# A change to a kernel

A Trainium2 kernel in Tile for eight cores. Each change is traced through the code before it is run; then its result is given, and at the end why.

## The inputs

From the reference program:

~~~python
kernel_name = 'mk_adaln_d1_jaxref_r8_90346e'
~~~

The reference program's inputs, by name, type and shape, before any split over the cores:

~~~text
L0_attn_hidden_states: bfloat16 [1, 1024, 256]
L0_attn_Wq: bfloat16 [256, 256]
L0_attn_Wk: bfloat16 [256, 64]
L0_attn_Wv: bfloat16 [256, 64]
L0_attn_Wo: bfloat16 [256, 256]
L0_ffn_gate_w: bfloat16 [60, 256]
L0_ffn_shared_gate_w: bfloat16 [1, 256]
L0_ffn_w13: bfloat16 [60, 352, 256]
L0_ffn_w2: bfloat16 [60, 256, 176]
L0_ffn_se_gate_up_w: bfloat16 [1408, 256]
L0_ffn_se_down_w: bfloat16 [256, 704]
L0_c: bfloat16 [1, 256]
L0_wmod: bfloat16 [256, 1536]
~~~

## The kernel

This version passes the check below.

~~~python
import numpy as np
import ml_dtypes
import concourse.bass as bass
from concourse import mybir
AF = mybir.ActivationFunctionType
ALU = mybir.AluOpType
AX = mybir.AxisListType
BF = mybir.dt.bfloat16
F32 = mybir.dt.float32
I32 = mybir.dt.int32
GROUPS = [list(range(8))]
CAP = 24
NV = 64
SAFE = 336400.0
def input_shard_spec():
    ranks = ("core_a", "core_b", "hbm")
    return {"L0_attn_hidden_states": (None, ranks, None)}
def _consts():
    ident = np.eye(128, dtype=np.float32)
    tri = np.triu(np.ones((128, 128), np.float32), 1)
    p = np.arange(128)
    sel = (p[:, None] == 32 * (p[None, :] // 32) + 16).astype(np.float32)
    row = (p % 32 == 16).astype(np.float32)
    return np.concatenate([ident, tri, sel[:, ::32], 1 - row[:, None], row[:, None]], axis=1).astype(ml_dtypes.bfloat16)
def _rope():
    inv = 1.0 / 10000.0 ** (np.arange(0, 8, 2, dtype=np.float32) / np.float32(8))
    f = np.arange(1024, dtype=np.float32)[:, None] * inv[None, :].astype(np.float32)
    c = np.repeat(np.cos(f), 2, axis=1)
    s = np.repeat(np.sin(f), 2, axis=1)
    s[:, 0::2] *= -1.0
    return np.concatenate([c, s], axis=1).astype(np.float32)
def kernel(tc, ins, outs):
    nc = tc.nc
    x_d = ins["L0_attn_hidden_states"]
    out_d = outs[0]
    wq_d, wk_d, wv_d, wo_d = (ins["L0_attn_W" + n] for n in "qkvo")
    gw_d, sgw_d = ins["L0_ffn_gate_w"], ins["L0_ffn_shared_gate_w"]
    w13_d, w2_d = ins["L0_ffn_w13"], ins["L0_ffn_w2"]
    seg_d, sed_d = ins["L0_ffn_se_gate_up_w"], ins["L0_ffn_se_down_w"]
    c_d, wm_d = ins["L0_c"], ins["L0_wmod"]
    pid_sp = nc.sync.partition_id()
    pid_pl = nc.gpsimd.partition_id()
    cst_d = nc.inline_tensor(_consts(), name="cst")
    rope_d = nc.inline_tensor(_rope(), name="ropetab")
    with (
        tc.sbuf_pool(name="w", bufs=1) as wp,
        tc.sbuf_pool(name="p2", bufs=3) as p2,
        tc.sbuf_pool(name="p4", bufs=4) as p4,
        tc.psum_pool(name="big", bufs=2) as pbig,
        tc.psum_pool(name="acc", bufs=2) as pacc,
        tc.psum_pool(name="tr", bufs=2) as ptr,
        tc.manual_schedule(engines={mybir.EngineType.PE, mybir.EngineType.Activation, mybir.EngineType.DVE, mybir.EngineType.Pool, mybir.EngineType.SP}),
    ):
        def T(shape, dt, name):
            return wp.tile(shape, dt, name=name)
        def BIG():
            return pbig.tile([128, 2, 512], F32, name="big", tag="big")
        def ACC():
            return pacc.tile([128, 512], F32, name="acc", tag="acc")
        def TRB():
            return ptr.tile([128, 8, 128], BF, name="trb", tag="tr")
        def TRF():
            return ptr.tile([128, 512], F32, name="trf", tag="tr")
        x = T([128, 256], BF, "x")
        cT = T([128, 2], BF, "cT")
        wm = T([128, 2, 512], BF, "wm")
        wm2 = T([128, 2, 1024], BF, "wm2")
        cst = T([128, 262], BF, "cst")
        wkv = T([128, 2, 160], BF, "wkv")
        rope = T([128, 16], F32, "rope")
        wq = T([128, 2, 384], BF, "wq")
        w13n = T([128, 8, 3, 256], BF, "w13n")
        wo = T([128, 4, 256], BF, "wo")
        wog = T([128, 4, 256], BF, "wog")
        gwn = T([128, 256], BF, "gwn")
        gwn_zero = T([128, 256], BF, "gwn_zero")
        w2n = T([128, 2, 8, 176], BF, "w2n")
        segn = T([128, 11, 256], BF, "segn")
        sedn = T([128, 2, 704], BF, "sedn")
        ident, tri = cst[:, 0:128], cst[:, 128:256]
        e0 = nc.s_assert_within(pid_sp * 8 - (pid_sp // 7) * 4, 0, 52, skip_runtime_bounds_check_because="rank is at most 7: 56 - 4")
        ex = bass.ds(e0, 8)
        wm_v = wm_d[:, :].rearrange("(k p) n -> p k n", p=128)
        nc.sync.dma_start(out=x[:], in_=x_d[0])
        nc.scalar.dma_start(out=cT[:], in_=c_d[0].rearrange("(k p) -> p k", p=128))
        nc.sync.dma_start(out=cst[:], in_=cst_d[:, :])
        nc.sync.dma_start(out=wm[:], in_=wm_v[:, :, 0:512])
        nc.sync.dma_start(out=wkv[:, :, 0:64], in_=wk_d[:, :].rearrange("(k p) n -> p k n", p=128))
        nc.sync.dma_start(out=wkv[:, :, 64:128], in_=wv_d[:, :].rearrange("(k p) n -> p k n", p=128))
        nc.sync.dma_start(out=wq[:, :, 0:256], in_=wq_d[:, :].rearrange("(k p) n -> p k n", p=128))
        nc.sync.dma_start(out=wm2[:], in_=wm_v[:, :, 512:1536])
        nc.sync.dma_start(out=rope[:], in_=rope_d[bass.ds(pid_sp * 128, 128), :])
        nc.sync.dma_start(out=w13n[:, :, 0, :], in_=w13_d[ex, 0:128, :].rearrange("e r k -> r e k"))
        nc.sync.dma_start(out=w13n[:, :, 1, :], in_=w13_d[ex, 176:304, :].rearrange("e r k -> r e k"))
        zst = T([128, 128], BF, "zst")
        zmv = T([128, 512], BF, "zmv")
        nc.vector.memset(zst[:], 0.0)
        nc.vector.memset(zmv[:], 0.0)
        wps = ACC()
        for _ in range(8):
            nc.tensor.matmul(wps[:], zst[:], zmv[:], start=True, stop=True)
        warm = T([128, 1], F32, "warm")
        nc.vector.memset(warm[:], 0.0)
        nc.scalar.activation(out=warm[:], in_=warm[:], func=AF.Exp)
        mhalf = T([128, 1], F32, "mhalf")
        nc.vector.memset(mhalf[:], -0.5)
        phalf = T([128, 1], F32, "phalf")
        nc.vector.memset(phalf[:], 0.5)
        kpad = T([128, 4, 32], BF, "kpad")
        nc.vector.memset(kpad[:, :, 31:32], 1.0)
        vmine = T([128, 4, 32], BF, "vmine")
        nc.vector.memset(vmine[:, :, 16:32], 0.0)
        nc.vector.memset(vmine[:, :, 16:17], 1.0)
        qpad = T([128, 4, 4, 32], BF, "qpad")
        nc.vector.memset(qpad[:, :, :, 31:32], 0.0)
        e70 = T([128, 1], F32, "e70")
        nc.vector.memset(e70[:], 70.0)
        ones = T([128, 32], BF, "ones")
        nc.vector.memset(ones[:], 1.0)
        kTm = T([128, 130], BF, "kTm")
        nc.vector.memset(kTm[:, 129:130], 0.0)
        nc.vector.memset(w13n[:, :, 2, :], 0.0)
        nc.gpsimd.memset(wo[:], 0.0)
        nc.gpsimd.memset(gwn_zero[:], 0.0)
        lgb = T([128, 65], F32, "lgb")
        ones32 = T([128, 128], F32, "ones32")
        nc.gpsimd.memset(lgb, 0.0)
        nc.gpsimd.memset(lgb[:, 56:60], -1e30)
        nc.gpsimd.memset(ones32[:], 1.0)
        wk_s = wkv[:, :, 0:64].rearrange("p k (g d) -> p k g d", g=4)
        wk_o = wkv[:, :, 128:160].rearrange("p k (g d) -> p k g d", g=4)
        wq_s = wq[:, :, 0:256].rearrange("p k (h d) -> p k h d", h=16)
        wq_o = wq[:, :, 256:384].rearrange("p k (h d) -> p k h d", h=16)
        identf = T([128, 128], F32, "identf")
        rowm = T([128, 6], F32, "rowm")
        ce = T([128, 2], F32, "ce")
        nc.scalar.activation(out=ce[:], in_=cT[:], func=AF.Exp, scale=-1.0)
        def layernorm_stats(src, name, mid=None):
            st = T([128, 6], F32, name + "st")
            nc.vector.bn_stats(st[:], src)
            if mid:
                mid()
            mv = T([128, 2], F32, name + "mv")
            nc.vector.bn_aggr(mv[:], st[:])
            ve = T([128, 1], F32, name + "ve")
            nc.vector.tensor_scalar(ve[:], mv[:, 1:2], 1e-5, None, op0=ALU.add)
            rstd = T([128, 1], F32, name + "rs")
            nc.gpsimd.tensor_tensor(rstd[:], ve[:], mhalf[:, 0:1], op=ALU.pow)
            return mv, rstd
        def normalize(src, mv, rstd, name):
            xn = T([128, 256], F32, name + "xn")
            nc.vector.tensor_scalar(xn[:], src, mv[:, 0:1], rstd[:], op0=ALU.subtract, op1=ALU.mult)
            return xn
        mvA, rstdA = layernorm_stats(x[:], "l1")
        nc.gpsimd.tensor_copy(identf[:], ident)
        nc.gpsimd.tensor_copy(rowm[:], cst[:, 256:262])
        for k in range(2):
            nc.gpsimd.tensor_copy(wk_o[:, k, :, 0:8:2], wk_s[:, k, :, 1:8:2])
            nc.gpsimd.tensor_copy(wk_o[:, k, :, 1:8:2], wk_s[:, k, :, 0:8:2])
        for k in range(2):
            nc.gpsimd.tensor_copy(wq_o[:, k, :, 0:8:2], wq_s[:, k, :, 1:8:2])
            nc.gpsimd.tensor_copy(wq_o[:, k, :, 1:8:2], wq_s[:, k, :, 0:8:2])
        nc.vector.tensor_scalar(ce[:], ce[:], 1.0, None, op0=ALU.add)
        cr = T([128, 2], F32, "cr")
        nc.vector.reciprocal(cr[:], ce[:])
        sc32 = T([128, 2], F32, "sc32")
        nc.vector.tensor_tensor(sc32[:], cr[:], cT[:], op=ALU.mult)
        sc = T([128, 2, 2], BF, "sc")
        nc.vector.tensor_copy(sc[:, 0, :], sc32[:])
        nc.vector.tensor_tensor(sc[:, 1, :], sc32[:], sc[:, 0, :], op=ALU.subtract)
        xnA = normalize(x[:], mvA, rstdA, "l1")
        def mod_cols(w, cols):
            ps = TRF()
            for i, c0 in enumerate(cols):
                for n in range(4):
                    nc.tensor.matmul(ps[:, i:i + 1], w[:, n % 2, c0:c0 + 128], sc[:, n // 2, n % 2:n % 2 + 1], start=(n == 0), stop=(n == 3))
            return ps
        modA = T([128, 4], F32, "modA")
        psm = mod_cols(wm, [0, 128, 256, 384])
        nc.vector.tensor_copy(modA[:, 0:2], psm[:, 0:2])
        nc.vector.tensor_scalar(modA[:, 2:4], psm[:, 2:4], 1.0, None, op0=ALU.add)
        def transpose_mod(xn, mod, name, after=None):
            hh = T([128, 2, 128], BF, name + "hi")
            h32 = T([128, 2, 128], F32, name + "f")
            hl = T([128, 2, 128], BF, name + "lo")
            pss = [TRF(), TRF()]
            for k in range(2):
                nc.tensor.transpose(pss[k][:, 0:128], xn[:, 128 * k:128 * k + 128], identf[:])
            if after:
                after()
            nc.vector.tensor_scalar(h32[:, 0, :], pss[0][:, 0:128], mod[:, 2:3], mod[:, 0:1], op0=ALU.mult, op1=ALU.add)
            nc.scalar.activation(out=h32[:, 1, :], in_=pss[1][:, 0:128], func=AF.Identity, scale=mod[:, 3:4], bias=mod[:, 1:2])
            nc.vector.tensor_copy(hh[:, 0], h32[:, 0])
            nc.vector.tensor_tensor(hl[:, 0], h32[:, 0], hh[:, 0], op=ALU.subtract)
            nc.vector.tensor_copy(hh[:, 1], h32[:, 1])
            nc.vector.tensor_tensor(hl[:, 1], h32[:, 1], hh[:, 1], op=ALU.subtract)
            return hh, hl
        hT, hTl = transpose_mod(xnA, modA, "h1")
        pkv = TRF()
        seq = [(hT, 0), (hT, 1), (hTl, 0), (hTl, 1)]
        for n, (h_, k) in enumerate(seq):
            nc.tensor.matmul(pkv[:, 0:160], h_[:, k, :], wkv[:, k, :], start=(n == 0), stop=(n == 3))
        pq = ACC()
        for n, (h_, k) in enumerate(seq):
            nc.tensor.matmul(pq[:, 0:384], h_[:, k, :], wq[:, k, :], start=(n == 0), stop=(n == 3))
        C, S_ = rope[:, 0:8], rope[:, 8:16]
        pk = pkv[:, 0:64].rearrange("p (g d) -> p g d", g=4)
        pks = pkv[:, 128:160].rearrange("p (g d) -> p g d", g=4)
        kv32 = T([128, 160], F32, "kv32")
        k32 = kv32[:, 0:64].rearrange("p (g d) -> p g d", g=4)
        k32s = kv32[:, 128:160].rearrange("p (g d) -> p g d", g=4)
        kt1 = T([128, 4, 8], F32, "kt1")
        kt2 = T([128, 4, 8], F32, "kt2")
        ksq = T([128, 4, 16], F32, "ksq")
        nc.vector.tensor_copy(kv32[:], pkv[:, 0:160])
        nc.scalar.activation(out=ksq[:], in_=k32, func=AF.Square)
        nc.scalar.copy(out=kpad[:, :, 8:16], in_=k32[:, :, 8:16])
        nc.scalar.copy(out=kpad[:, :, 24:31], in_=k32[:, :, 8:15])
        nc.vector.tensor_tensor(kt1[:], k32[:, :, 0:8], C[:, None, :].broadcast_to([128, 4, 8]), op=ALU.mult)
        nc.vector.tensor_tensor(kt2[:], k32s, S_[:, None, :].broadcast_to([128, 4, 8]), op=ALU.mult)
        nc.vector.tensor_tensor(kpad[:, :, 0:8], kt1[:], kt2[:], op=ALU.add)
        nc.vector.tensor_copy(kpad[:, :, 17:24], kpad[:, :, 1:8])
        with nc.allow_low_precision("norm bound"):
            nc.vector.tensor_reduce(kpad[:, :, 16:17], ksq[:], axis=AX.X, op=ALU.add)
        psk = TRB()
        nc.tensor.transpose(psk[:, 0, :], kpad[:].rearrange("p g d -> p (g d)"), ident)
        km1 = T([128, 1], F32, "km1")
        nc.vector.reduce_max(km1[:], psk[:, 0, :], axis=AX.X)
        nc.vector.tensor_scalar(kTm[:, 0:128], psk[:, 0, :], rowm[:, 4:5], None, op0=ALU.mult)
        nc.vector.tensor_scalar(kTm[:, 128:129], km1[:], rowm[:, 5:6], None, op0=ALU.mult)
        nc.scalar.copy(out=vmine[:, :, 0:16], in_=kv32[:, 64:128].rearrange("p (g d) -> p g d", g=4))
        kT = T([128, 8, 130], BF, "kT")
        vA = T([128, 8, 4, 32], BF, "vA")
        vAf, vmf = vA[:].rearrange("p r g d -> p r (g d)"), vmine[:].rearrange("p g d -> p (g d)")
        with tc.collective(replica_groups=GROUPS, shared_outs=[kT[:]], sems=1, stream="k") as cc:
            inc = cc.remote_dma_broadcast_einops(kT[:], kTm[:], remote_sem=cc.sems[0], repeat="R p f -> S p R f")
            cc.wait_inc(cc.sems[0], inc, acquire=[kT[:]])
        with tc.collective(replica_groups=GROUPS, shared_outs=[vAf], sems=1, stream="v") as cc:
            inc = cc.remote_dma_broadcast_einops(vAf, vmf, remote_sem=cc.sems[0], repeat="R p f -> S p R f")
            cc.wait_inc(cc.sems[0], inc, acquire=[vAf])
        q32 = T([128, 4, 4, 16], F32, "q32")
        q32h = q32[:].rearrange("p g j d -> p (g j) d")
        pq16 = pq[:, 0:256].rearrange("p (h d) -> p h d", h=16)
        pqs = pq[:, 256:384].rearrange("p (h d) -> p h d", h=16)
        qpv = qpad[:].rearrange("p j g d -> p g j d")
        qt1 = T([128, 16, 8], F32, "qt1")
        qt2 = T([128, 16, 8], F32, "qt2")
        qsq = T([128, 16, 16], F32, "qsq")
        qn2 = T([128, 16], F32, "qn2")
        qn = T([128, 16], F32, "qn")
        nc.scalar.copy(out=q32h[:, :, 8:16], in_=pq16[:, :, 8:16])
        nc.scalar.activation(out=qsq[:].rearrange("p h d -> p (h d)"), in_=pq[:, 0:256], func=AF.Square)
        nc.vector.tensor_tensor(qt1[:], pq16[:, :, 0:8], C[:, None, :].broadcast_to([128, 16, 8]), op=ALU.mult)
        nc.vector.tensor_tensor(qt2[:], pqs, S_[:, None, :].broadcast_to([128, 16, 8]), op=ALU.mult)
        nc.vector.tensor_tensor(q32h[:, :, 0:8], qt1[:], qt2[:], op=ALU.add)
        nc.scalar.copy(out=qpv[:, :, :, 0:16], in_=q32[:])
        nc.vector.tensor_reduce(qn2[:], qsq[:], axis=AX.X, op=ALU.add)
        nc.vector.tensor_single_scalar(qn[:].bitcast(I32), qn2[:].bitcast(I32), 1, op=ALU.logical_shift_right)
        nc.vector.tensor_single_scalar(qn[:].bitcast(I32), qn[:].bitcast(I32), 0x1FBD1DF5, op=ALU.add)
        kmx = T([128, 1], F32, "kmx")
        kadd = T([128, 1], F32, "kadd")
        nc.vector.reduce_max(kmx[:], kT[:, :, 128], axis=AX.X)
        nc.vector.tensor_scalar(qpv[:, :, :, 16], qn[:].rearrange("p (g j) -> p g j", g=4), -1.0663, None, op0=ALU.mult)
        nc.vector.tensor_single_scalar(kadd[:].bitcast(I32), kmx[:].bitcast(I32), 1, op=ALU.logical_shift_right)
        nc.vector.tensor_tensor(qpv[:, :, :, 17:31], q32[:, :, :, 1:15], qpv[:, :, :, 1:15], op=ALU.subtract)
        nc.vector.tensor_single_scalar(kadd[:].bitcast(I32), kadd[:].bitcast(I32), 0x1FBD1DF5, op=ALU.add)
        w13T = T([128, 8, 2, 384], BF, "w13T")
        w2A = T([128, 8, 256], BF, "w2A")
        segT = T([128, 2, 11, 128], BF, "segT")
        sedT = T([128, 6, 256], BF, "sedT")
        g32 = T([128, 2, 65], F32, "g32")
        gwm = T([128, 2, 65], F32, "gwm")
        on_act = [True]
        def evac(dst, src):
            if on_act[0]:
                nc.scalar.copy(out=dst, in_=src)
            else:
                nc.vector.tensor_copy(dst, src)
        def fill_gu(i0):
            ps = TRB()
            for i in range(2):
                for k in range(2):
                    for b in range(2):
                        nc.tensor.transpose(ps[:, 4 * i + 2 * k + b, :], w13n[:, i0 + i, b, 128 * k:128 * k + 128], ident)
            evac(w13T[:, i0:i0 + 2, :, 0:256], ps[:].rearrange("p (i k b) c -> p i k (b c)", i=2, k=2))
        def fill_rem(i0, late=False):
            ps = pbig.tile([128, 2, 8, 128], BF, name="bigb", tag="big")[:, 0] if late else TRB()
            for i in range(4):
                for k in range(2):
                    nc.tensor.transpose(ps[:, 2 * i + k, :], w13n[:, i0 + i, 2, 128 * k:128 * k + 128], ident)
            evac(w13T[:, i0:i0 + 4, :, 256:384], ps[:].rearrange("p (i k) c -> p i k c", k=2))
        def fill_w2(dst, i0, defer=False):
            r, c = (128, 0) if dst is w2A else (48, 128)
            ps = pbig.tile([128, 2, 8, 128], BF, name="bigb", tag="big")[:, 0]
            for a in range(4):
                for hh in range(2):
                    nc.tensor.transpose(ps[0:r, 2 * a + hh, :], w2n[:, hh, i0 + a, c:c + r], ident)
            if defer:
                return ps
            if dst is w2B:
                evac(w2B[16 * i0:16 * i0 + 48, :, :].rearrange("p e h -> p (e h)"), ps[0:48].rearrange("p b c -> p (b c)"))
                return
            evac(dst[0:r, i0:i0 + 4, :].rearrange("p e h -> p (e h)"), ps[0:r].rearrange("p b c -> p (b c)"))
        def fill_seg(b0, b1, late=False):
            ps = pbig.tile([128, 2, 8, 128], BF, name="bigb", tag="big")[:, 0] if late else TRB()
            n = b1 - b0
            for k in range(2):
                for b in range(b0, b1):
                    nc.tensor.transpose(ps[:, n * k + b - b0, :], segn[:, b, 128 * k:128 * k + 128], ident)
            evac(segT[:, :, b0:b1, :], ps[:, 0:2 * n, :].rearrange("p (k b) c -> p k b c", k=2))
        def fill_sed(b0, b1):
            ps = pacc.tile([128, 8, 128], BF, name="accb", tag="acc")
            for b in range(b0, b1):
                n = 128 if b < 5 else 64
                for hh in range(2):
                    nc.tensor.transpose(ps[0:n, 2 * (b - b0) + hh, :], sedn[:, hh, 128 * b:128 * b + n], ident)
            return ps
        def evac_sed(b1, ps):
            if b1 == 6:
                evac(sedT[:, 4, :], ps[:, 0:2, :].rearrange("p b c -> p (b c)"))
                evac(sedT[0:64, 5, :], ps[0:64, 2:4, :].rearrange("p b c -> p (b c)"))
            else:
                evac(sedT[:, 0:4, :].rearrange("p b h -> p (b h)"), ps[:].rearrange("p b c -> p (b c)"))
        modB = T([128, 4], F32, "modB")
        gsg = T([128, 512], F32, "gsg")
        gmg = T([128, 512], F32, "gmg")
        grc = T([128, 256], F32, "grc")
        scB = T([128, 2, 2, 128], BF, "scB")
        gab = T([128, 2, 256], F32, "gab")
        ga, gb = gab[:, 0, :], gab[:, 1, :]
        def fill_mod():
            psm2 = mod_cols(wm2, [256, 384, 512, 640])
            nc.vector.tensor_copy(modB[:, 0:2], psm2[:, 0:2])
            nc.vector.tensor_scalar(modB[:, 2:4], psm2[:, 2:4], 1.0, None, op0=ALU.add)
        gps = []
        def gate_floor(n):
            g, sg, mg = gab[:, n, :], gsg[:, 256 * n:256 * n + 256], gmg[:, 256 * n:256 * n + 256]
            nc.gpsimd.tensor_scalar(sg, g, 0.0, 2.0, op0=ALU.is_ge, op1=ALU.mult)
            nc.gpsimd.tensor_scalar(sg, sg, -1.0, None, op0=ALU.add)
            nc.gpsimd.tensor_tensor(mg, g, sg, op=ALU.mult)
            nc.gpsimd.tensor_scalar(mg, mg, 0.25, None, op0=ALU.max)
            nc.gpsimd.tensor_tensor(g, mg, sg, op=ALU.mult)
        def fill_gates(h):
            if h == 0:
                gps.append(TRF())
            ps = gps[0]
            for n in range(4):
                nc.tensor.matmul(ps[:, 256 * h:256 * h + 256], scB[:, n // 2, n % 2, :], wm2[:, n % 2, 768 * h:768 * h + 256], start=(n == 0), stop=(n == 3))
            if h == 0:
                return
            gf_ = gab[:].rearrange("p n c -> p (n c)")
            nc.vector.tensor_copy(gf_, ps[:])
            gate_floor(0)
            nc.gpsimd.tensor_tensor(wog[:], wo[:], ga[:, None, :].broadcast_to([128, 4, 256]), op=ALU.mult)
        def gate_recip(n):
            c = slice(256 + 64 * n, 320 + 64 * n)
            nc.vector.reciprocal(grc[:, 64 * n:64 * n + 64], gmg[:, c])
        gcs = T([128, 65], F32, "gcs")
        gct = T([128, 65], F32, "gct")
        sbB = T([128, 2, 128], F32, "sbB")
        def fill_gw():
            ps = TRB()
            for k in range(2):
                nc.tensor.transpose(ps[:, k, :], gwn[:, 128 * k:128 * k + 128], ident)
            nc.vector.tensor_copy(g32[:], ps[:, 0:2, 0:65])
            for k in range(2):
                nc.gpsimd.tensor_scalar(gwm[:, k, :], g32[:, k, :], modB[:, 2 + k:3 + k], None, op0=ALU.mult)
            nc.gpsimd.tensor_copy(sbB[:], modB[:, 0:2, None].broadcast_to([128, 2, 128]))
        def fill_gate_consts(n):
            ps = TRF()
            for k in range(2):
                nc.tensor.matmul(ps[:, 0:65], sbB[:, k, :] if n else ones32[:], (g32 if n else gwm)[:, k, :], start=(k == 0), stop=(k == 1))
            if n:
                nc.vector.tensor_tensor(gct[:], ps[:, 0:65], lgb, op=ALU.add)
            else:
                nc.vector.tensor_copy(gcs[:], ps[:, 0:65])
        flag = T([1, 1], I32, "flag")
        qmx = T([128, 1], F32, "qmx")
        ksm = T([128, 1], F32, "ksm")
        def fill_flag_a():
            nc.vector.reduce_max(qmx[:], qn[:], axis=AX.X)
            nc.vector.reduce_sum(ksm[:], kTm[:, 0:128], axis=AX.X)
            nc.vector.tensor_tensor(ksm[:], ksm[:], ksm[:], op=ALU.mult)
        def fill_flag_b():
            ft = T([1, 4], F32, "ft")
            ps = TRF()
            for n, v in enumerate((qmx, kadd, ksm)):
                nc.tensor.transpose(ps[0:1, 128 * n:128 * n + 128], v[:], identf[:])
            nc.vector.reduce_max(ft[:, 0:2], ps[0:1, 0:256].rearrange("p (n t) -> p n t", n=2), axis=AX.X)
            nc.vector.reduce_sum(ft[:, 2:3], ps[0:1, 256:384], axis=AX.X)
            nc.gpsimd.tensor_tensor(ft[:, 0:2], ft[:, 0:2], ft[:, 0:2], op=ALU.mult)
            nc.gpsimd.tensor_scalar(ft[:, 1:2], ft[:, 1:2], 1.48, None, op0=ALU.mult)
            nc.gpsimd.tensor_scalar(ft[:, 2:3], ft[:, 2:3], 5.3 / 16384, None, op0=ALU.mult)
            nc.gpsimd.tensor_tensor(ft[:, 1:2], ft[:, 1:2], ft[:, 2:3], op=ALU.add)
            nc.gpsimd.tensor_tensor(ft[:, 0:1], ft[:, 0:1], ft[:, 1:2], op=ALU.mult)
            nc.gpsimd.tensor_scalar(flag[:], ft[:, 0:1], SAFE, None, op0=ALU.is_gt)
        def pre_warm(n, w=512):
            for _ in range(n):
                nc.tensor.matmul(wps[:, 0:w], zst[:], zmv[:, 0:w], start=True, stop=True)
        wps = ACC()
        pre_warm(4)
        psw = TRB()
        for i in range(2):
            for k in range(2):
                for b in range(2):
                    nc.tensor.transpose(psw[:, 4 * i + 2 * k + b, :], w13n[:, i, b, 128 * k:128 * k + 128], ident)
        pre_warm(1)
        psq0 = pbig.tile([128, 2, 8, 128], BF, name="bigb", tag="big")[:, 0]
        nc.tensor.transpose(psq0[:, 0, :], qpad[:, 0].rearrange("p g d -> p (g d)"), ident)
        qT0 = T([128, 128], BF, "qT0")
        nc.scalar.copy(out=qT0[:], in_=psq0[:, 0, :])
        psq = TRB()
        for j in range(1, 4):
            nc.tensor.transpose(psq[:, j, :], qpad[:, j].rearrange("p g d -> p (g d)"), ident)
        qT = T([128, 4, 128], BF, "qT")
        on_act[0] = False
        pre_warm(1, 256)
        kTf = T([128, 8, 128], BF, "kTf")
        for hf in range(2):
            nc.vector.tensor_scalar(kTf[:, 4 * hf:4 * hf + 4], kT[:, 4 * hf:4 * hf + 4, 0:128], kadd[:], None, op0=ALU.add)
        nc.vector.tensor_copy(qT[:, 1:4], psq[:, 1:4])
        evac(w13T[:, 0:2, :, 0:256], psw[:].rearrange("p (i k b) c -> p i k (b c)", i=2, k=2))
        nc.gpsimd.tensor_scalar(gwn[:], gwn_zero[:], kadd[:], 0.0, op0=ALU.mult, op1=ALU.mult)
        nc.sync.dma_start(out=gwn[0:56, :], in_=gw_d[0:56, :])
        nc.sync.dma_start(out=gwn[60:64, :], in_=gw_d[56:60, :])
        nc.sync.dma_start(out=gwn[64:65, :], in_=sgw_d[:, :])
        wo_v = wo_d[:, :].rearrange("(g j d) n -> g d j n", g=4, j=4)
        for g in range(4):
            nc.sync.dma_start(out=wo[32 * g:32 * g + 16, :, :], in_=wo_v[g])
        nc.sync.dma_start(out=segn[:, 0:5, :], in_=seg_d[0:640, :].rearrange("(b p) k -> p b k", p=128))
        nc.sync.dma_start(out=segn[:, 5:10, :], in_=seg_d[704:1344, :].rearrange("(b p) k -> p b k", p=128))
        nc.sync.dma_start(out=segn[0:64, 10, :], in_=seg_d[640:704, :])
        nc.sync.dma_start(out=segn[64:128, 10, :], in_=seg_d[1344:1408, :])
        nc.sync.dma_start(out=w13n[0:48, :, 2, :], in_=w13_d[ex, 128:176, :].rearrange("e r k -> r e k"))
        nc.sync.dma_start(out=w13n[64:112, :, 2, :], in_=w13_d[ex, 304:352, :].rearrange("e r k -> r e k"))
        nc.sync.dma_start(out=sedn[:], in_=sed_d[:, :].rearrange("(k p) f -> p k f", p=128))
        for hh in range(2):
            nc.sync.dma_start(out=w2n[:, hh], in_=w2_d[ex, 128 * hh:128 * hh + 128, :].rearrange("e h i -> h e i"))
        hA = [T([128, 2, 256], BF, "hA%d" % p) for p in range(4)]
        hB = [T([128, 2, 192], BF, "hB%d" % p) for p in range(4)]
        w2B = T([128, 4, 256], BF, "w2B")
        iota_i = T([128, CAP * NV], I32, "iota_i")
        iota1 = T([128, CAP, NV], BF, "iota1")
        nc.gpsimd.tensor_copy(scB[:].rearrange("p n k c -> p (n k) c"), sc[:].rearrange("p n k -> p (n k)")[:, :, None].broadcast_to([128, 4, 128]))
        nc.gpsimd.iota(iota_i[:], pattern=[[1, CAP], [0, NV]], base=1, channel_multiplier=0)
        nc.gpsimd.tensor_copy(iota1[:].rearrange("p s e -> p (s e)"), iota_i[:])
        nc.gpsimd.memset(w2B[:], 0.0)
        for p in range(4):
            nc.gpsimd.memset(hA[p][:, 0, 192:256], 0.0)
            nc.gpsimd.memset(hB[p][:], 0.0)
        OT = ACC()
        pat = ACC()
        On = T([128, 4, 128], BF, "On")
        def norm_a(j):
            otc = p2.tile([128, 128], F32, name="otc", tag="otc")
            nc.vector.tensor_copy(otc[:], OT[:, 128 * j:128 * j + 128])
            return otc
        def norm_l(otc):
            ps = TRF()
            nc.tensor.matmul(ps[:, 0:4], otc[:], rowm[:, 0:4], start=True, stop=True)
            r4 = p2.tile([128, 4], F32, name="r4", tag="r4")
            h4 = p2.tile([128, 2, 4], BF, name="h4", tag="h4")
            rb = p2.tile([128, 2, 4, 32], BF, name="rb", tag="rb")
            nc.vector.tensor_scalar(r4[:], ps[:, 0:4], 1e-36, None, op0=ALU.max)
            nc.vector.reciprocal(r4[:], r4[:])
            nc.vector.tensor_copy(h4[:, 0], r4[:])
            nc.vector.tensor_tensor(h4[:, 1], r4[:], h4[:, 0], op=ALU.subtract)
            nc.vector.tensor_copy(rb[:], h4[:, :, :, None].broadcast_to([128, 2, 4, 32]))
            return rb
        def norm_b(dst, otc, rb):
            ps = TRF()
            for n in range(2):
                nc.tensor.matmul(ps[:, 0:128], rb[:, n].rearrange("p g d -> p (g d)"), ident, start=(n == 0), stop=(n == 1))
            nc.vector.tensor_tensor(dst, otc[:], ps[:, 0:128], op=ALU.mult)
        def proj(j):
            nc.tensor.matmul(px[:, 0:256], On[:, j, :], wog[:, j, :], start=(j == 0), stop=(j == 3))
        def pv(j, kh, Ps):
            for k4 in range(4):
                kt = 4 * kh + k4
                for g in range(4):
                    nc.tensor.matmul(OT[32 * g:32 * g + 32, 128 * j:128 * j + 128], vA[:, kt, g, :], Ps[g // 2][:, g % 2, 128 * k4:128 * k4 + 128],
                                     start=(kt == 0), stop=(kt == 7), tile_position=(0, 32 * g))
                if j == 3:
                    for g in range(4):
                        nc.tensor.matmul(pat[32 * g:32 * g + 32, 384:512], ones[:], Ps[g // 2][:, g % 2, 128 * k4:128 * k4 + 128],
                                         start=(kt == 0), stop=(kt == 7), tile_position=(0, 32 * g))
        def keep_warm(n):
            for _ in range(n):
                nc.tensor.matmul(pat[:, 256:512], zst[:], zmv[:, 0:256], start=True, stop=True)
        def scores(q, kh, gp):
            sps = BIG()
            for k4 in range(4):
                for a in range(2):
                    r = slice(64 * gp + 32 * a, 64 * gp + 32 * a + 32)
                    nc.tensor.matmul(sps[:, a, 128 * k4:128 * k4 + 128], kTf[r, 4 * kh + k4, :], q[r, :],
                                     start=True, stop=True, tile_position=(64 * gp + 32 * a, 0))
            P = p4.tile([128, 2, 512], BF, name="P", tag="P")
            nc.scalar.activation(out=P[:], in_=sps[:], func=AF.Exp, scale=0.25, bias=e70[:])
            return P
        nrm = {}
        Ps = {}
        def N(step, j):
            def run():
                if step == "l":
                    nrm[j] = (nrm[j], norm_l(nrm[j]))
                else:
                    norm_b(On[:, j, :], *nrm[j])
            return run
        def PV(u):
            def run():
                pv(u // 2, u % 2, Ps.pop(u))
                if u % 2 == 1 and u < 7:
                    nrm[u // 2] = norm_a(u // 2)
            return run
        F = lambda f, *a: (lambda: f(*a))
        work = [
            [],
            [F(fill_gu, 2), F(keep_warm, 1)],
            [F(fill_gu, 4), F(keep_warm, 1)],
            [PV(0), fill_mod],
            [F(fill_gu, 6)],
            [PV(1), fill_gw],
            [N("l", 0), F(fill_seg, 0, 4)],
            [PV(2), F(fill_gates, 0)],
            [F(fill_gates, 1), N("b", 0)],
            [PV(3), F(fill_gate_consts, 0), fill_flag_a],
            [N("l", 1), F(fill_seg, 4, 8)],
            [PV(4), F(fill_gate_consts, 1)],
            [N("b", 1), F(fill_rem, 0)],
            [PV(5), fill_flag_b, F(gate_floor, 1)],
            [N("l", 2)],
            [PV(6), N("b", 2)],
        ]
        for v in range(16):
            Ps.setdefault(v // 2, []).append(scores(qT[:, v // 4, :] if v >= 4 else qT0[:], v // 2 % 2, v % 2))
            for f in work[v]:
                f()
        on_act[0] = True
        fill_w2(w2B, 0)
        PV(7)()
        rl = T([128, 128], F32, "rl")
        nc.vector.reciprocal(rl[:], pat[:, 384:512])
        flag_v = nc.values_load(flag[0:1, 0:1], min_val=0, max_val=1)
        with tc.If(flag_v > 0):
            qj = T([128, 4, 32], BF, "qj")
            qTj = T([128, 128], BF, "qTj")
            mxj = T([128, 4], F32, "mxj")
            Onj = T([128, 128], BF, "Onj")
            acO = T([128, 128], F32, "acO")
            acL = T([128, 128], F32, "acL")
            kTk = T([128, 128], BF, "kTk")
            vAk = T([128, 4, 32], BF, "vAk")
            Pk = T([128, 4, 128], BF, "Pk")
            def q_transposed():
                ps = TRB()
                nc.tensor.transpose(ps[:, 0, :], qj[:].rearrange("p g d -> p (g d)"), ident)
                nc.vector.tensor_copy(qTj[:], ps[:, 0, :])
            with tc.For_i(0, 4, 1) as jv:
                nc.vector.tensor_copy(qj[:], qpad[:, bass.ds(jv, 1), :, :].rearrange("p o g d -> p (o g) d"))
                nc.vector.memset(qj[:, :, 16:17], 0.0)
                q_transposed()
                for g in range(4):
                    sps = BIG()
                    r = slice(32 * g, 32 * g + 32)
                    for hf in range(2):
                        nc.tensor.matmul(sps[:, hf, :], qTj[r, :], kTf[r, 4 * hf:4 * hf + 4, :].rearrange("p r t -> p (r t)"),
                                         start=True, stop=True, tile_position=(32 * g, 0))
                    nc.vector.reduce_max(mxj[:, g:g + 1], sps[:].rearrange("p a b -> p (a b)"), axis=AX.X)
                nc.vector.tensor_scalar(qj[:, :, 31], mxj[:], -1.0, None, op0=ALU.mult)
                q_transposed()
                nc.vector.memset(acO[:], 0.0)
                nc.vector.memset(acL[:], 0.0)
                with tc.For_i(0, 8, 1) as kv:
                    nc.vector.tensor_copy(kTk[:], kTf[:, bass.ds(kv, 1), :].rearrange("p o t -> p (o t)"))
                    nc.vector.tensor_copy(vAk[:], vA[:, bass.ds(kv, 1), :, :].rearrange("p o g d -> p (o g) d"))
                    sps = [BIG(), BIG()]
                    for g in range(4):
                        r = slice(32 * g, 32 * g + 32)
                        nc.tensor.matmul(sps[g // 2][:, g % 2, 0:128], kTk[r, :], qTj[r, :], start=True, stop=True, tile_position=(32 * g, 0))
                    for n in range(2):
                        nc.scalar.activation(out=Pk[:, 2 * n:2 * n + 2, :], in_=sps[n][:, :, 0:128], func=AF.Exp, scale=0.25, bias=e70[:])
                    for g in range(4):
                        nc.tensor.matmul(OT[32 * g:32 * g + 32, 384:512], vAk[:, g, :], Pk[:, g, :], start=True, stop=True, tile_position=(0, 32 * g))
                    for g in range(4):
                        nc.tensor.matmul(pat[32 * g:32 * g + 32, 384:512], ones[:], Pk[:, g, :], start=True, stop=True, tile_position=(0, 32 * g))
                    nc.vector.tensor_tensor(acO[:], acO[:], OT[:, 384:512], op=ALU.add)
                    nc.vector.tensor_tensor(acL[:], acL[:], pat[:, 384:512], op=ALU.add)
                nc.vector.reciprocal(rl[:], acL[:])
                nc.vector.tensor_tensor(Onj[:], acO[:], rl[:], op=ALU.mult)
                nc.vector.tensor_copy(On[:, bass.ds(jv, 1), :].rearrange("p o t -> p (o t)"), Onj[:])
            nc.vector.tensor_copy(OT[:, 384:512], acO[:])
        nc.vector.tensor_tensor(On[:, 3, :], OT[:, 384:512], rl[:], op=ALU.mult)
        px = TRF()
        for j in range(3):
            proj(j)
        w2mid = fill_w2(w2B, 4, defer=True)
        proj(3)
        nc.scalar.copy(out=w2B[64:112, :, :].rearrange("p e h -> p (e h)"), in_=w2mid[0:48].rearrange("p b c -> p (b c)"))
        w2early = fill_w2(w2A, 0, defer=True)
        x1 = T([128, 256], F32, "x1")
        wrm = ACC()
        def idle_warm(n):
            for _ in range(n):
                nc.tensor.matmul(wrm[:, 0:256], zst[:], zmv[:, 0:256], start=True, stop=True)
        nc.vector.tensor_tensor(x1[:], px[:, 0:256], x[:], op=ALU.add)
        pst = [TRF(), TRF()]
        for k in range(2):
            nc.tensor.transpose(pst[k][:, 0:128], x1[:, 128 * k:128 * k + 128], identf[:])
        x1T = T([128, 2, 128], F32, "x1T")
        for k in range(2):
            nc.scalar.copy(out=x1T[:, k], in_=pst[k][:, 0:128])
        fill_w2(w2A, 4)
        mvB, rstdB = layernorm_stats(x1[:], "l2")
        plg = TRF()
        for k in range(2):
            nc.tensor.matmul(plg[:, 0:65], x1T[:, k, :], gwm[:, k, :], start=(k == 0), stop=(k == 1))
        fill_rem(4, True)
        fill_seg(8, 11, True)
        idle_warm(3)
        nmean = T([128, 1], F32, "nmean")
        nc.vector.tensor_scalar(nmean[:], mvB[:, 0:1], -1.0, None, op0=ALU.mult)
        nc.vector.tensor_copy(w2A[:, 0:4, :].rearrange("p e h -> p (e h)"), w2early.rearrange("p b c -> p (b c)"))
        lr = T([128, 65], F32, "lr")
        lg = T([128, 65], F32, "lg")
        nc.vector.scalar_tensor_tensor(lr[:], gcs[:], nmean[:], plg[:, 0:65], op0=ALU.mult, op1=ALU.add)
        nc.vector.scalar_tensor_tensor(lg[:], lr[:], rstdB[:], gct[:], op0=ALU.mult, op1=ALU.add)
        top8 = T([128, 8], F32, "top8")
        nc.vector.max(top8[:], lg[:, 0:NV])
        mask = T([128, NV], BF, "mask")
        nc.vector.tensor_scalar(mask[:], lg[:, 0:NV], top8[:, 3:4], None, op0=ALU.is_ge)
        nm1 = T([128, 1], F32, "nm1")
        nc.gpsimd.tensor_scalar(nm1[:], top8[:, 0:1], -1.0, None, op0=ALU.mult)
        xn2 = T([128, 256], BF, "xn2")
        nc.vector.tensor_scalar(xn2[:], x1[:], mvB[:, 0:1], rstdB[:], op0=ALU.subtract, op1=ALU.mult)
        ex_ = T([128, NV], F32, "ex_")
        se = T([128, 1], F32, "se")
        sgz = T([128, 1], F32, "sgz")
        nc.scalar.activation(out=sgz[:], in_=lg[:, 64:65], func=AF.Exp, scale=-1.0)
        nc.scalar.activation(out=ex_[:], in_=lg[:, 0:NV], func=AF.Exp, bias=nm1[:], accum_out=se[:])
        ppos = TRF()
        nc.tensor.matmul(ppos[:, 0:NV], tri, mask[:], start=True, stop=True)
        psx = TRB()
        for k in range(2):
            nc.tensor.transpose(psx[:, k, :], xn2[:, 128 * k:128 * k + 128], ident)
        h2T = T([128, 2, 128], BF, "h2T")
        idle_warm(3)
        for k in range(2):
            nc.scalar.activation(out=h2T[:, k, :], in_=psx[:, k, :], func=AF.Identity, scale=modB[:, 2 + k:3 + k], bias=modB[:, k:k + 1])
        posp = T([128, NV], BF, "posp")
        nc.vector.scalar_tensor_tensor(posp[:], ppos[:, 0:NV], 1.0, mask[:], op0=ALU.add, op1=ALU.mult)
        S = T([128, CAP, NV], BF, "S")
        for hf in range(2):
            hs_ = slice(32 * hf, 32 * hf + 32)
            nc.vector.tensor_tensor(S[:, :, hs_], iota1[:, :, hs_], posp[:, None, hs_].broadcast_to([128, CAP, 32]), op=ALU.is_equal)
        rse = T([128, 1], F32, "rse")
        nc.vector.reciprocal(rse[:], se[:])
        cw = T([128, NV], BF, "cw")
        nc.vector.scalar_tensor_tensor(cw[:], ex_[:], rse[:], mask[:], op0=ALU.mult, op1=ALU.mult)
        Sw1 = T([128, 8, 2, 64], BF, "Sw1")
        Sw2 = T([128, 4, 2, 64], BF, "Sw2")
        def combine_weights(h):
            cwv = cw[:].rearrange("p (r h i) -> p h i r", h=2, i=4)[:, h, :, :, None].broadcast_to([128, 4, 8, 8])
            for b in range(3):
                src = S[:, 8 * b:8 * b + 8, :].rearrange("p s (r h i) -> p h i r s", h=2, i=4)[:, h]
                if b == 2 - 2 * h:
                    dst = Sw2[:, :, h, :]
                else:
                    dst = Sw1[:, 4 * h:4 * h + 4, b - h, :]
                nc.gpsimd.tensor_tensor(dst.rearrange("p i (r s) -> p i r s", s=8), src, cwv, op=ALU.mult)
        ov = T([128, NV], BF, "ov")
        nc.gpsimd.tensor_single_scalar(ov[:], posp[:], CAP + 0.5, op=ALU.is_gt)
        ovn = T([1, NV], I32, "ovn")
        ovt = T([1, 1], I32, "ovt")
        combine_weights(0)
        combine_weights(1)
        xs = [T([128, 8, 8 * CAP], BF, "xs%d" % k) for k in range(2)]
        xin = [T([128, 8, 8 * CAP], BF, "xin%d" % k) for k in range(2)]
        disp = tc.collective(replica_groups=GROUPS, shared_outs=[xin[0][:], xin[1][:]], sems=2, stream="d")
        cc = disp.__enter__()
        incs = []
        Sv = S[:].rearrange("p s e -> p e s")
        for k in range(2):
            for rp in range(2):
                if k == 0:
                    bg = BIG()
                    big = [bg[:, 0], bg[:, 1]]
                elif rp == 0:
                    big = [ACC()[:], ACC()[:]]
                else:
                    big = [TRF()[:], TRF()[:]]
                for n in range(2):
                    r2 = 2 * rp + n
                    nc.tensor.matmul(big[n][:, 0:16 * CAP].rearrange("p (e s) -> p e s", s=CAP), xn2[:, 128 * k:128 * k + 128], Sv[:, 16 * r2:16 * r2 + 16, :], start=True, stop=True)
                if k == 0:
                    pieces = [(bg[:, :, 0:16 * CAP].rearrange("p a (r f) -> p a r f", r=2), xs[k][:, 4 * rp:4 * rp + 4, :].rearrange("p (a r) f -> p a r f", a=2), rp)]
                else:
                    pieces = [(big[n][:, 0:16 * CAP].rearrange("p (r f) -> p r f", r=2), xs[k][:, 4 * rp + 2 * n:4 * rp + 2 * n + 2, :], n) for n in range(2)]
                for src, dst, on_scalar in pieces:
                    if not on_scalar:
                        nc.vector.tensor_scalar(dst, src, modB[:, 2 + k:3 + k], modB[:, k:k + 1], op0=ALU.mult, op1=ALU.add)
                    else:
                        nc.scalar.activation(out=dst, in_=src, func=AF.Identity, scale=modB[:, 2 + k:3 + k], bias=modB[:, k:k + 1])
            incs.append(cc.remote_dma_broadcast_einops(xin[k][:], xs[k][:], remote_sem=cc.sems[k], rearrange="R p S f -> S p R f"))
        for k in range(2):
            cc.wait_inc(cc.sems[k], incs[k], acquire=[xin[k][:]])
        disp.__exit__(None, None, None)
        nc.scalar.activation(out=warm[:], in_=se[:], func=AF.Silu)
        wrm = ACC()
        nc.vector.tensor_scalar(sgz[:], sgz[:], 1.0, None, op0=ALU.add)
        sgate = T([128, 1], F32, "sgate")
        nc.vector.reciprocal(sgate[:], sgz[:])
        gT = BIG()
        uT = BIG()
        gf = gT[:].rearrange("p a b -> p (a b)")
        uf = uT[:].rearrange("p a b -> p (a b)")
        for b in range(5):
            for k in range(2):
                nc.tensor.matmul(gf[:, 128 * b:128 * b + 128], segT[:, k, b, :], h2T[:, k, :], start=(k == 0), stop=(k == 1))
        for k in range(2):
            nc.tensor.matmul(uf[:, 640:768], segT[:, k, 10, :], h2T[:, k, :], start=(k == 0), stop=(k == 1))
        for b in range(5):
            for k in range(2):
                nc.tensor.matmul(uf[:, 128 * b:128 * b + 128], segT[:, k, 5 + b, :], h2T[:, k, :], start=(k == 0), stop=(k == 1))
        pov = uT[:, 1, 256:512]
        nc.tensor.matmul(pov[0:1, 0:NV], ones[:, 0:1], ov[:], start=True, stop=True)
        sed0 = fill_sed(0, 4)
        sed1 = fill_sed(4, 6)
        on_act[0] = False
        gate_recip(0)
        nc.vector.tensor_copy(ovn[:], pov[0:1, 0:NV])
        nc.vector.reduce_max(ovt[:], pov[0:1, 0:NV], axis=AX.X)
        evac_sed(4, sed0)
        evac_sed(6, sed1)
        on_act[0] = True
        sgs = T([128, 768], BF, "sgs")
        hs = T([128, 768], BF, "hs")
        nc.scalar.activation(out=sgs[:, 0:640], in_=gf[:, 0:640], func=AF.Silu)
        nc.scalar.activation(out=sgs[0:64, 640:768], in_=uf[0:64, 640:768], func=AF.Silu)
        nc.vector.tensor_tensor(hs[0:64, 640:768], sgs[0:64, 640:768], uf[64:128, 640:768], op=ALU.mult)
        nc.vector.tensor_tensor(hs[:, 0:640], sgs[:, 0:640], uf[:, 0:640], op=ALU.mult)
        SwTa = T([128, 8, 128], BF, "SwTa")
        SwTb = T([128, 4, 128], BF, "SwTb")
        def sw_transpose():
            ps = TRB()
            for i in range(4):
                nc.tensor.transpose(ps[:, i, :], Sw2[:, i].rearrange("p b f -> p (b f)"), ident)
            for i in range(4):
                nc.tensor.transpose(ps[:, 4 + i, :], Sw1[:, i].rearrange("p b f -> p (b f)"), ident)
            nc.scalar.copy(out=SwTa[:], in_=ps[:])
        def sw_transpose_last():
            ps = TRB()
            for i in range(4):
                nc.tensor.transpose(ps[:, i, :], Sw1[:, 4 + i].rearrange("p b f -> p (b f)"), ident)
            nc.vector.tensor_copy(SwTb[:], ps[:, 0:4])
        sw_transpose()
        NS = 8 * CAP
        oo = [T([128, n, 256], BF, "oo%d" % n_) for n_, n in enumerate((6, 3, 3))]
        rr = [T([128, n, 256], BF, "rr%d" % n_) for n_, n in enumerate((6, 3, 3))]
        piece = ((0, 0), (0, 3), (1, 0), (2, 0))
        def exp_a(p):
            if p == 0:
                g, u = ACC()[:], ACC()[:]
            else:
                gu = BIG()
                g, u = gu[:, 0], gu[:, 1]
            rem = TRF()
            for t, dst in ((0, g), (2, rem[:]), (1, u)):
                for a in range(2):
                    i = p + 4 * a
                    o = dst[:, NS * a:NS * a + NS].rearrange("p (b r s) -> p b r s", b=3, r=8)
                    for k in range(2):
                        mv = xin[k][:, :, CAP * i:CAP * i + CAP].rearrange("p r (b s) -> p b r s", b=3)
                        nc.tensor.matmul(o, w13T[:, i, k, 128 * t:128 * t + 128], mv, start=(k == 0), stop=(k == 1))
            sgA = p2.tile([128, 2 * NS], BF, name="sgA", tag="sgA")
            sgB = p2.tile([48, 2 * NS], BF, name="sgB", tag="sgB")
            nc.scalar.activation(out=sgA[:], in_=g[:, 0:2 * NS], func=AF.Silu)
            nc.scalar.activation(out=sgB[:], in_=rem[0:48, 0:2 * NS], func=AF.Silu)
            nc.vector.tensor_tensor(hA[p][:, :, 0:NS], sgA[:].rearrange("p (a c) -> p a c", a=2), u[:, 0:2 * NS].rearrange("p (a c) -> p a c", a=2), op=ALU.mult)
            for a in range(2):
                nc.vector.tensor_tensor(hB[p][64 * a:64 * a + 48, a, :], sgB[:, NS * a:NS * a + NS], rem[64:112, NS * a:NS * a + NS], op=ALU.mult)
        def exp_b(p):
            o, cb = oo[piece[p][0]], piece[p][1]
            po1 = ACC()
            po2 = ACC()
            fA, fB = hA[p][:].rearrange("p a c -> p (a c)"), hB[p][:].rearrange("p a c -> p (a c)")
            for a, c, cB in ((0, 0, 0), (1, 320, 256)):
                nc.tensor.matmul(po1[:, 256 * a:256 * a + 256], fA[:, c:c + 128], w2A[:, p + 4 * a, :], start=True, stop=False)
                nc.tensor.matmul(po1[:, 256 * a:256 * a + 256], fB[:, cB:cB + 128], w2B[:, p, :], start=False, stop=True)
            for a, c in ((0, 128), (1, 192)):
                nc.tensor.matmul(po2[:, 0:256], fA[:, c:c + 128], w2A[:, p + 4 * a, :], start=(a == 0), stop=False)
            nc.tensor.matmul(po2[:, 0:256], fB[:, 128:256], w2B[:, p, :], start=False, stop=True)
            nc.scalar.copy(out=o[:, cb:cb + 2, :].rearrange("p a f -> p (a f)"), in_=po1[:])
            nc.vector.tensor_copy(o[:, cb + 2, :], po2[:, 0:256])
        def shared_down(ps, b0, b1):
            for b in range(b0, b1):
                m = 128 if b < 5 else 64
                nc.tensor.matmul(ps[:, 0:256], hs[0:m, 128 * b:128 * b + 128], sedT[0:m, b, :], start=(b == 0), stop=(b == 5))
        def send(h):
            with tc.collective(replica_groups=GROUPS, shared_outs=[rr[h][:]], sems=1, stream="r%d" % h) as cc:
                inc = cc.remote_dma_broadcast_einops(rr[h][:], oo[h][:], remote_sem=cc.sems[0], rearrange="R (h S s) i f -> S (h R s) i f", sizes={"s": 8, "h": 2})
                cc.wait_inc(cc.sems[0], inc, acquire=[rr[h][:]])
        exp_a(0)
        gate_recip(2)
        exp_a(1)
        for p in range(4):
            if 0 < p < 3:
                exp_a(p + 1)
            exp_b(p)
            if p > 0:
                send(p - 1)
            if p == 2:
                sw_transpose_last()
                shb = BIG()
                psh = shb[:, 0]
                shared_down(psh, 0, 4)
            if p == 3:
                shared_down(psh, 4, 6)
            if p == 0:
                gate_recip(1)
            if p == 1:
                gate_recip(3)
                x1g = T([128, 256], F32, "x1g")
                nc.gpsimd.tensor_tensor(grc[:], grc[:], gsg[:, 256:512], op=ALU.mult)
                nc.gpsimd.tensor_tensor(x1g[:], x1[:], grc[:], op=ALU.mult)
        z = T([128, 256], F32, "z")
        zs = T([128, 2, 256], BF, "zs")
        nc.vector.scalar_tensor_tensor(z[:], psh[:, 0:256], sgate[:], x1g[:], op0=ALU.mult, op1=ALU.add)
        nc.scalar.copy(out=zs[:, 0], in_=z[:])
        nc.vector.tensor_tensor(zs[:, 1], z[:], zs[:, 0], op=ALU.subtract)
        pc = ACC()
        def term(p, b):
            w = (SwTa[:, 4 + p, :], SwTb[:, p, :], SwTa[:, p, :])[b]
            return w, rr[piece[p][0]][:, piece[p][1] + b, :]
        terms = [term(p, b) for b in (2, 0, 1) for p in range(3)] + [(ident, zs[:, 0])] + [term(3, b) for b in (2, 0, 1)] + [(ident, zs[:, 1])]
        for n, (w, m) in enumerate(terms):
            nc.tensor.matmul(pc[:, 0:256], w, m, start=(n == 0), stop=(n == len(terms) - 1))
        ovt_v = nc.values_load(ovt[0:1, 0:1], min_val=0, max_val=128)
        with tc.If(ovt_v > 0):
            cwo = T([128, NV], F32, "cwo")
            nc.vector.tensor_tensor(cwo[:], cw[:], ov[:], op=ALU.mult)
            wb = T([128, 3, 256], BF, "wb")
            w2b_ = T([128, 2, 176], BF, "w2b_")
            wbT = T([128, 2, 384], BF, "wbT")
            w2bT = T([128, 2, 256], BF, "w2bT")
            sgo = T([128, 256], BF, "sgo")
            ho = T([128, 256], BF, "ho")
            yt = T([128, 256], F32, "yt")
            cwe = T([128, 1], F32, "cwe")
            nc.vector.memset(wb[:, 2, :], 0.0)
            with tc.For_i(0, NV, 1) as v:
                cnt = nc.values_load(ovn[0:1, bass.ds(v, 1)], min_val=0, max_val=128)
                with tc.If(cnt > 0):
                    e = nc.s_assert_within(v - (v // 60) * 4, 0, 59, skip_runtime_bounds_check_because="v is below 64: 63 - 4")
                    one = bass.ds(e, 1)
                    for dst, r0, n in ((wb[:, 0, :], 0, 128), (wb[:, 1, :], 176, 128), (wb[0:48, 2, :], 128, 48), (wb[64:112, 2, :], 304, 48)):
                        nc.sync.dma_start(out=dst, in_=w13_d[one, r0:r0 + n, :].rearrange("e r k -> (e r) k"))
                    nc.sync.dma_start(out=w2b_[:], in_=w2_d[one, :, :].rearrange("e (hh p) i -> p (e hh) i", p=128))
                    ps = TRB()
                    for k in range(2):
                        for b in range(3):
                            nc.tensor.transpose(ps[:, 3 * k + b, :], wb[:, b, 128 * k:128 * k + 128], ident)
                    nc.vector.tensor_copy(wbT[:].rearrange("p k c -> p (k c)"), ps[:, 0:6, :].rearrange("p b c -> p (b c)"))
                    ps = TRB()
                    for hh in range(2):
                        nc.tensor.transpose(ps[:, hh, :], w2b_[:, hh, 0:128], ident)
                        nc.tensor.transpose(ps[0:48, 2 + hh, :], w2b_[:, hh, 128:176], ident)
                    nc.vector.tensor_copy(w2bT[:, 0, :], ps[:, 0:2, :].rearrange("p b c -> p (b c)"))
                    nc.vector.tensor_copy(w2bT[0:48, 1, :], ps[0:48, 2:4, :].rearrange("p b c -> p (b c)"))
                    gu = BIG()
                    for t, o in ((0, gu[:, 0, 0:128]), (2, gu[:, 0, 128:256]), (1, gu[:, 1, 0:128])):
                        for k in range(2):
                            nc.tensor.matmul(o, wbT[:, k, 128 * t:128 * t + 128], h2T[:, k, :], start=(k == 0), stop=(k == 1))
                    nc.scalar.activation(out=sgo[:], in_=gu[:, 0, 0:256], func=AF.Silu)
                    nc.vector.tensor_tensor(ho[:, 0:128], sgo[:, 0:128], gu[:, 1, 0:128], op=ALU.mult)
                    nc.vector.tensor_tensor(ho[0:48, 128:256], sgo[0:48, 128:256], gu[64:112, 0, 128:256], op=ALU.mult)
                    po = ACC()
                    nc.tensor.matmul(po[:, 0:256], ho[:, 0:128], w2bT[:, 0, :], start=True, stop=False)
                    nc.tensor.matmul(po[:, 0:256], ho[0:48, 128:256], w2bT[0:48, 1, :], start=False, stop=True)
                    nc.vector.tensor_copy(cwe[:], cwo[:, bass.ds(v, 1)])
                    nc.vector.tensor_scalar(yt[:], po[:, 0:256], cwe[:], None, op0=ALU.mult)
                    nc.vector.tensor_tensor(pc[:, 0:256], pc[:, 0:256], yt[:], op=ALU.add)
        yo = T([128, 256], BF, "yo")
        nc.vector.tensor_tensor(yo[:], pc[:, 0:256], gb, op=ALU.mult)
        every = T([128, 8, 256], BF, "every")
        hv = [slice(0, 64), slice(64, 128)]
        with tc.collective(replica_groups=GROUPS, shared_outs=[every[:]], sems=2, stream="o") as cc:
            incs = [cc.remote_dma_broadcast_einops(every[h], yo[h], remote_sem=cc.sems[n], repeat="R p f -> S p R f") for n, h in enumerate(hv)]
            for n, h in enumerate(hv):
                cc.wait_inc(cc.sems[n], incs[n], acquire=[every[h]])
        for h in hv:
            nc.scalar.dma_start(out=out_d[0].rearrange("(r p) f -> p r f", p=128)[h], in_=every[h])
~~~

## The check

Each version is built for the chip and then run in the instruction-level simulator with its race detector on. The run must end, and the outputs must be finite and agree with the reference within bounds. A version can fail by a data race, a semaphore race, a deadlock, NaN or inf, wrong values, a read of memory that it has not written, or a refusal by the build. The simulator fills memory that was never written with NaN and refuses most reads of bytes that still belong to an earlier tile. Tile gives a tile its slot at its first write; tiles of one tag take their slots in the order in which the code first writes them, while other ready work may be reordered; a deadlock over slots is found when the kernel is built.

## Change 1, to the kernel above

~~~diff
--- before.py
+++ after.py
@@ -535,9 +535,14 @@
             Ps.setdefault(v // 2, []).append(scores(qT[:, v // 4, :] if v >= 4 else qT0[:], v // 2 % 2, v % 2))
             for f in work[v]:
                 f()
+        fill_w2(w2B, 0)
         on_act[0] = True
-        fill_w2(w2B, 0)
         PV(7)()
+        px = pat
+        for j in range(3):
+            proj(j)
+        w2mid = fill_w2(w2B, 4, defer=True)
+        nc.scalar.copy(out=w2B[64:112, :, :].rearrange("p e h -> p (e h)"), in_=w2mid[0:48].rearrange("p b c -> p (b c)"))
         rl = T([128, 128], F32, "rl")
         nc.vector.reciprocal(rl[:], pat[:, 384:512])
         flag_v = nc.values_load(flag[0:1, 0:1], min_val=0, max_val=1)
@@ -589,13 +594,10 @@
                 nc.vector.tensor_tensor(Onj[:], acO[:], rl[:], op=ALU.mult)
                 nc.vector.tensor_copy(On[:, bass.ds(jv, 1), :].rearrange("p o t -> p (o t)"), Onj[:])
             nc.vector.tensor_copy(OT[:, 384:512], acO[:])
+            for j in range(3):
+                proj(j)
         nc.vector.tensor_tensor(On[:, 3, :], OT[:, 384:512], rl[:], op=ALU.mult)
-        px = TRF()
-        for j in range(3):
-            proj(j)
-        w2mid = fill_w2(w2B, 4, defer=True)
         proj(3)
-        nc.scalar.copy(out=w2B[64:112, :, :].rearrange("p e h -> p (e h)"), in_=w2mid[0:48].rearrange("p b c -> p (b c)"))
         w2early = fill_w2(w2A, 0, defer=True)
         x1 = T([128, 256], F32, "x1")
         wrm = ACC()
~~~

### Trace

1. Hunks, in order.
 - `fill_w2(w2B, 0)` moves above `on_act[0] = True`: its evacuation of `w2B[0:48]` goes from ScalarE to VectorE. Tag `big`.
 - After `PV(7)()`: `px = pat`, so `px` is the second `acc` bank, columns 0:256; `proj(0..2)`, the `w2mid` transposes (tag `big`) and the ScalarE copy into `w2B[64:112]` move before `rl` and the If.
 - Inside the If, after its loops: `proj(0..2)` again.
 - After the If: `px = TRF()` (tag `tr`), the old projections and the `w2mid` lines go; `proj(3)` stays.

2. Evacuation engine. With `on_act[0]` False, `evac` runs `nc.vector.tensor_copy(w2B[0:48]..., ps[0:48]...)`: bf16 PSUM read, SBUF write, both from partition 0, legal. The zeros come from the earlier `nc.gpsimd.memset(w2B[:], 0.0)`, which waits on nothing from these lines. `w2n` is loaded before the loop.

3. `big` slots, two. v=14 takes a, v=15 takes b. `fill_w2(w2B,0)` needs a, freed by the v=14 Exp; `w2mid` needs b, freed by the v=15 Exp, already ahead of the new copy on ScalarE. PE order is transposes, `PV(7)`, `proj(0..2)`, `w2mid`; none waits on something behind it. Then `w2early` takes a (after the VectorE evacuation), `fill_w2(w2A,4)` takes b (after the `w2mid` copy), and `fill_rem(4, True)` waits for the VectorE copy of `w2early`, which depends on `x1` statistics, not on later PE work. Inside the If, both slots can be freed, since both evacuations are issued before it. No cycle.

4. Does `proj(0)` with `start=True` damage the row sums in `pat[:, 384:512]`? It clears bits over the whole 2 KiB bank in all four quadrants. The sums ended with `stop=(kt == 7)` in `PV(7)`, earlier on PE. The Trainium skill's PSUM page states that only bits are cleared and the data stays readable. `nc.vector.reciprocal(rl[:], pat[:, 384:512])` therefore reads the finished sums. The kernel already reads such data in `fill_gates`, where the second half's start clears bits for the first half before `ps[:]` is copied.

5. Can the reciprocal collide with `proj` in the bank? It is written after `proj(0..2)`, and both touch one tile, so Tile's bank-level dependency serializes VectorE behind PE. `proj(3)` needs `On[:, 3, :]`, which needs `rl`, so it lies after the reciprocal by data as well.

6. Normal path accumulation. `proj(0)` overwrites columns 0:256, bits set; `proj(1)`, `proj(2)` add; `w2mid` goes to a `big` bank and leaves these bits alone; `proj(3)` adds and stops. The value equals the old sum. `keep_warm`, which writes `pat[:, 256:512]`, ran only at v=1 and v=2. Inputs: `On[:, 0..2]` come from `N("b", 0)`, `N("b", 1)` and `N("b", 2)` at v=8, 12, 15; `wog` from `fill_gates(1)` at v=8.

7. Flagged path. The loop matmuls into `pat[32g.., 384:512]` with `start=True` clear the bits of the open projection, so an unrepeated `proj(3)` would overwrite. Also `On` slots 0..2 are rewritten by `On[:, bass.ds(jv, 1), :]`. By the chip's rules both are repaired for the values by the added `proj(j)` in the If: j=0 starts afresh over 0:256, j=1,2 add, `proj(3)` follows. `rl` is rewritten there too, and `OT[:, 384:512]` receives `acO`.

8. `acc` slots. `OT` and `pat` hold both. `pat` now lives until `x1` reads `px[:, 0:256]`. `wrm = ACC()` is first written at `idle_warm(3)`, after `proj(3)` and the `x1` transposes on PE; `OT` is freed by the `On[:, 3, :]` multiply and `pat` by the `x1` add, neither waiting on `idle_warm`. The dispatch pair of `ACC()` comes much later. On `tr`, one tile fewer is in flight: `pst` takes both slots after `norm_b`'s are read.

9. Names and operands. `proj` finds `px` at call time, after `px = pat`. The `x1` add has one PSUM input. `w2B[64:112]` from `w2mid[0:48]` on ScalarE is an unchanged instruction, merely earlier, and disjoint from `w2B[0:48]`.

10. Nothing is left open on the normal path. The riskiest new access is the projection sharing a bank with the softmax sums; the normal path is closed by bits-only clearing plus the order of `PV(7)` before `proj(0)`, and on the flagged path the repeated `proj(j)` rebuilds the values by the chip's rules. The forecast is a pass.

Verdict before the run: it passes the check (chance of passing: 90 in 100).

### Result

The version passed the check.

## Why change 1 passed

A near version deadlocked:

~~~text
concourse.bass_interp.DeadlockException: Deadlock detected!
Tile trb_987 (needed by I-973, BassTileLoopBlock from kernel.py::563) is waiting for a slot of tag 'tr' of pool 'tr' (bufs=2); only 1 of that tag's slots is held (by trf_933), but this control-flow block can't start until as many are free as its body uses.
If the tiles on a line above must be live at the same time, raise bufs= for their tag or give some of them another tag.
Core 0 deadlocked waiting for tile slot trb_987 (space=PSUM, bytes=262144, tag=Some("tr_tr_114")) in instruction I-973
[cut]
~~~

From that version to this one:

~~~diff
--- before.py
+++ after.py
@@ -539,5 +539,5 @@
         on_act[0] = True
         PV(7)()
-        px = TRF()
+        px = pat
         for j in range(3):
             proj(j)
~~~

The easiest place to break was the life of `px` across the If, which the change created by projecting before it. The loop in the flagged branch calls `q_transposed()` twice per trip, each taking a `TRB()` of tag `tr`, which has two slots. By the message, such a block "can't start until as many are free as its body uses".

The near version wrote `px = TRF()` there. `proj(0)` fills that tile before the If and the `x1` add reads it after, so one `tr` slot is still held at the block. The message shows `trb_987` waiting with one slot held by `trf_933`. That is `px`: replacing that one tile is the whole difference from the version that passed. Its release stands behind the block, and the block needs that slot.

`px = pat` takes no `tr` slot. It extends the hold on an `acc` slot, but the If body creates no `ACC()` tile: it writes the existing `OT` and `pat`. Its `BIG()` tiles find both `big` slots free, because the tiles of `fill_w2(w2B, 0)` and `w2mid` are both copied out before the If.

By the chip's rules sharing `pat` keeps the values: `start=True` clears bits, not the row sums (PSUM page), and the repeated `proj(j)` rebuilds columns 0:256 after the loop has cleared the bits. Whether the flagged branch executed is not shown.

On a chip. No chip run of this version is shown, and a pass in the simulator leaves that open.

The trace in hindsight. The pass was forecast with most risks closed. Steps 4 and 6 decide the values on the normal path, and step 3 frees both `big` slots before the If. The deciding slot fact was passed over: step 8 says of `tr` that "one tile fewer is in flight" and that `pst` takes both slots, without saying that the loop in the If needs both slots, and it follows `acc` to `wrm` without noting that the If body creates no `ACC()`. The result settles that no slot cycle remains and that the values are right on the path the run took; which path the flag chose is not shown, so step 7's flagged-path values may not have been tested.

To carry over. When a tile is made to live across an If or loop, count the slots of its tag that the tiles created in the block's body need and check that they are free while it lives; when it shares a PSUM bank and quadrant with `start=True` matmuls in the block, they clear the bits of its open partial sum, so by the chip's rules a later matmul without `start=True` no longer adds onto it, unless it is rebuilt first, as the repeated `proj(j)` does here.
